# A change to a kernel

A Trainium2 kernel in Tile. Each change is traced through the code before it is run; then its result is given, and at the end why.

## The inputs

The reference program's inputs, by name, type and shape:

~~~text
x: float32 [2, 1024, 256]
ctx_1024: float32 [2, 77, 256]
mask_BxSxS2_ik1: int32 [2, 1024, 77]
L0_attn_Wq: float32 [256, 256]
L0_attn_Wk: float32 [256, 256]
L0_attn_Wv: float32 [256, 256]
L0_attn_rel_table: float32 [511, 16]
L0_attn_gamma: float32 [256]
L0_attn_beta: float32 [256]
L0_xattn_Wq: float32 [16, 256, 16]
L0_xattn_Wk: float32 [16, 256, 16]
L0_xattn_Wv: float32 [16, 256, 16]
L0_xattn_Wu: float32 [256, 256]
L0_xattn_bu: float32 [256]
L0_ffn_W1: float32 [8, 256, 1024]
L0_ffn_b1: float32 [8, 1024]
L0_ffn_W2: float32 [8, 1024, 256]
L0_ffn_b2: float32 [8, 256]
L0_ffn_gate_W: float32 [256, 8]
L0_ffn_shared_W: float32 [256, 256]
L0_ffn_shared_b: float32 [256]
L0_ffn_gamma: float32 [256]
L0_ffn_beta: float32 [256]
~~~

## The kernel

This version passes the check below. Parts that the changes do not touch are left out, as marked.

~~~python
from contextlib import ExitStack
import concourse.bass as bass
import concourse.tile as tile
from concourse import mybir
from concourse.masks import make_identity
from concourse._compat import with_exitstack
F32 = mybir.dt.float32
I32 = mybir.dt.int32
AF = mybir.ActivationFunctionType
ALU = mybir.AluOpType
AX = mybir.AxisListType
P = 128
B = 2
S = 1024
D = 256
H = 16
DH = 16
N = B * S
NT = N // P
QT = S // P
NG = 4
T2 = 77
E = 8
HID = 1024
NH = HID // P
LAG = 10
TS = 256
NTE = (2 * N + E * (TS - 1)) // TS
NS = NTE * TS // P
FLAT = 510
M_TAB = 1016
@with_exitstack
def decoder_kernel(
# ... lines 34 to 36 left out
    context: bass.AP,
    mask: bass.AP,
    a_wq: bass.AP,
    a_wk: bass.AP,
    a_wv: bass.AP,
    a_relT: bass.AP,
    a_gamma: bass.AP,
    a_beta: bass.AP,
    c_wq: bass.AP,
    c_wk: bass.AP,
    c_wv: bass.AP,
    c_wu: bass.AP,
    c_bu: bass.AP,
    f_w1: bass.AP,
# ... lines 51 to 59 left out
):
    nc = tc.nc
    const = ctx.enter_context(tc.tile_pool(name="const", bufs=1))
    small = ctx.enter_context(tc.tile_pool(name="small", bufs=4))
    work = ctx.enter_context(tc.tile_pool(name="work", bufs=2))
    psum = ExitStack()
    ctx.enter_context(psum)
    def banks(name, bufs):
        return psum.enter_context(tc.tile_pool(name=name, bufs=bufs, space=bass.MemoryType.PSUM))
    ps2, ps1 = banks("ps2a", 3), banks("ps1a", 2)
    def big(name):
        return ps2.tile([P, 2, 512], F32, tag="big", name=name)
    def one(name):
        return ps1.tile([P, 512], F32, tag="one", name=name)
    flip = [0]
    def evacuate(dst, src):
        flip[0] ^= 1
        if flip[0]:
            nc.vector.tensor_copy(dst, src)
        else:
            nc.scalar.copy(dst, src)
    dram = ctx.enter_context(tc.tile_pool(name="dram", bufs=1, space=bass.MemoryType.DRAM))
    xnd = dram.tile([N, D], F32, name="xnd")
    pairs = dram.tile([2 * N, D], F32, name="pairs")
    xs = const.tile([P, NT, D], F32, name="xs")
    xf = x.rearrange("b s d -> (b s) d")
    outf = out.rearrange("b s d -> (b s) d")
    for c in range(4):
        nc.sync.dma_start(
            out=xs[:, 4 * c : 4 * c + 4, :],
            in_=xf[512 * c : 512 * c + 512, :].rearrange("(t p) d -> p t d", p=P),
        )
    def load_rows(src, name, cols, pool=const):
        t = pool.tile([P, 2, cols], F32, name=name)
        nc.scalar.dma_start(out=t, in_=src.rearrange("(kc p) f -> p kc f", p=P))
        return t
    def load_bcast(src, name):
        t = const.tile([P, D], F32, name=name)
        nc.gpsimd.dma_start(out=t, in_=src.rearrange("(o d) -> o d", o=1).to_broadcast([P, D]))
        return t
    ident = const.tile([P, P], F32, name="ident")
    make_identity(nc, ident)
    own, extra, use = [], [], []
    i32 = ident.rearrange("p (g r) -> p g r", r=32)
    for i in range(2):
        rows = [const.tile([P, 1], F32, name=f"{n}{i}") for n in ("own", "extra", "use")]
        nc.vector.tensor_reduce(rows[0], i32[:, :, DH * i : DH * i + DH], AX.XY, ALU.add)
        nc.vector.tensor_reduce(rows[1], i32[:, :, DH * (1 - i)], AX.X, ALU.add)
        nc.vector.tensor_tensor(rows[2], rows[0], rows[1], ALU.add)
        for all_, row in zip((own, extra, use), rows):
            all_.append(row)
    nhalf = const.tile([P, NT], F32, name="nhalf")
    nc.gpsimd.memset(nhalf, -0.5)
    def norm_scale(mv, n, eps):
        r = small.tile([P, NT], F32, tag="rstd", name="rstd")
        nc.vector.tensor_scalar(r[:, :n], mv[:, :, 1], eps, None, ALU.add)
        nc.gpsimd.tensor_tensor(r[:, :n], r[:, :n], nhalf[:, :n], ALU.pow)
        return r
    def stats(src, n):
        st = small.tile([P, NT, 6], F32, tag="bnst", name="bnst")
        mv = small.tile([P, NT, 2], F32, tag="bnmv", name="bnmv")
        for t in range(n):
            nc.vector.bn_stats(st[:, t, :], src[:, t, :])
            nc.vector.bn_aggr(mv[:, t, :], st[:, t, :])
        return mv[:, :n, :]
    def normalized(c, live=None):
        src = xs[:, 4 * c : 4 * c + 4, :]
        mv = stats(src, 4)
        r = norm_scale(mv, 4, 1e-5)
        if live is not None:
            nc.vector.tensor_tensor(r[:, :4], r[:, :4], live, ALU.mult)
        xn = work.tile([P, 4, D], F32, tag="xn", name="xn")
        for t in range(4):
            nc.vector.tensor_scalar(
                xn[:, t, :], src[:, t, :], mv[:, t, 0:1], r[:, t : t + 1], ALU.subtract, ALU.mult
            )
        return xn
    def transposed(xn, dst):
        pt = big("pxT")
        for kc in range(2):
            for t in range(4):
                nc.tensor.transpose(
                    pt[:, kc, t * P : (t + 1) * P], xn[:, t, kc * P : (kc + 1) * P], ident
                )
        evacuate(dst, pt)
    def normalized_T(c, dst):
        transposed(normalized(c), dst)
    def add_rows(c, row):
        src = xs[:, 4 * c : 4 * c + 4, :]
        nc.gpsimd.tensor_tensor(src, src, row.unsqueeze(1).to_broadcast([P, 4, D]), ALU.add)
    def affine_residual(o, dst, c, gamma, eps):
        mv = stats(o, 4)
        r = norm_scale(mv, 4, eps)
        for t in range(4):
            nc.vector.scalar_tensor_tensor(
                o[:, t, :], o[:, t, :], mv[:, t, 0:1], gamma, ALU.subtract, ALU.mult
            )
        for t in range(4):
            nc.vector.scalar_tensor_tensor(
                dst[:, t, :], o[:, t, :], r[:, t : t + 1], xs[:, 4 * c + t, :], ALU.mult, ALU.add
            )
    xnT = const.tile([P, 2, N], F32, name="xnT")
    keep = ExitStack()
    kp = keep.enter_context(tc.tile_pool(name="keep", bufs=1))
    bias_o = kp.tile([P, B, QT, D], F32, name="bias_o")
    att = ExitStack()
    at1 = att.enter_context(tc.tile_pool(name="at1", bufs=1))
    at2 = att.enter_context(tc.tile_pool(name="at2", bufs=2))
    first = ExitStack()
    fst = first.enter_context(tc.tile_pool(name="fst", bufs=1))
    wv = load_rows(a_wv, "wv", D, fst)
    wqk = {}
    for name, src in (("wq", a_wq), ("wk", a_wk)):
        raw = load_rows(src, f"{name}raw", D, fst)
        w = at1.tile([P, 2, 2, 4, 2, DH], F32, name=f"{name}2")
        for kc in range(2):
            for G in range(2):
                nc.gpsimd.tensor_copy(
                    w[:, kc, G],
                    raw[:, kc, P * G : P * G + P].rearrange("p (i h d) -> p h i d", i=2, h=4),
                )
        wqk[name] = w.rearrange("p kc g h i d -> p kc (g h i d)")
    gamma_a = load_bcast(a_gamma, "gamma_a")
    beta_a = load_bcast(a_beta, "beta_a")
    def load_heads(src, name, pool):
        t = pool.tile([P, 2, H, DH], F32, name=name)
        for kc in range(2):
            nc.sync.dma_start(
                out=t[:, kc, :, :], in_=src[:, kc * P : (kc + 1) * P, :].rearrange("h p k -> p h k")
            )
        return t.rearrange("p kc h k -> p kc (h k)")
    cx = fst.tile([P, B, D], F32, name="cx")
    for b in range(B):
        nc.sync.dma_start(out=cx[:T2, b, :], in_=context[b])
    mk = fst.tile([P, NT, T2], I32, name="mk")
    nc.sync.dma_start(out=mk, in_=mask.rearrange("b (t p) k -> p (b t) k", p=P))
    cwk = load_heads(c_wk, "cwk", fst)
    cwv = load_heads(c_wv, "cwv", fst)
    cwq = load_heads(c_wq, "cwq", const)
    cwu = const.tile([P, 2, D], F32, name="cwu")
    nc.sync.dma_start(out=cwu, in_=c_wu.rearrange("(kc p) f -> p kc f", p=P))
    bu = load_bcast(c_bu, "bu")
    fgw = load_rows(f_gate, "fgw", E)
    tab = fst.tile([P, M_TAB], F32, name="tab")
    rows = fst.tile([16, FLAT + 8], F32, name="rows")
    nc.scalar.dma_start(out=rows[:, : FLAT + 1], in_=a_relT)
    nc.vector.tensor_copy(
        rows[:, FLAT + 1 :], rows[:, FLAT : FLAT + 1].to_broadcast([16, 7])
    )
    for a in range(8):
        nc.gpsimd.dma_start(
            out=tab[16 * a : 16 * a + 16, : FLAT + 1], in_=rows[:, a : a + FLAT + 1]
        )
    nc.vector.tensor_copy(
        tab[:, FLAT + 1 :], tab[:, FLAT : FLAT + 1].to_broadcast([P, M_TAB - FLAT - 1])
    )
    vaug = at1.tile([P, QT, H, 32, B], F32, name="vaug")
    nc.gpsimd.memset(vaug, 0.0)
    nc.gpsimd.memset(vaug.rearrange("p k h r b -> p (k h) r b")[:, :, DH, :], 1.0)
    shifts = {}
    for i in range(2):
        for qb in range(2):
            m = at1.tile([P, 4, NG, 32], F32, name=f"shift{i}{qb}")
            nc.gpsimd.memset(m, 0.0)
            shifts[i, qb] = m
    for c in range(4):
        normalized_T(c, xnT[:, :, 512 * c : 512 * c + 512])
        add_rows(c, beta_a)
        b, k0 = c // 2, 4 * (c % 2)
        pv = big("pv").rearrange("p a (t f) -> p (a t) f", f=D)
        for t in range(4):
            for kc in range(2):
                nc.tensor.matmul(
                    pv[:, t, :],
                    lhsT=xnT[:, kc, (4 * c + t) * P : (4 * c + t + 1) * P],
                    rhs=wv[:, kc, :],
# ... lines 236 to 238 left out
        evacuate(
            vaug[:, k0 : k0 + 4, :, 0:DH, b],
            pv.rearrange("p t (h d) -> p t h d", h=H),
        )
    pf = one("pflat")
    for kt in range(QT):
        nc.tensor.matmul(
            pf,
            lhsT=tab[:, FLAT : FLAT + P],
            rhs=vaug[:, kt, :, 0:DH, :],
            start=(kt == 0),
            stop=(kt == QT - 1),
        )
    pf = pf.rearrange("p (h d b) -> p h d b", b=B, d=DH)
    for g in range(NG):
        if 960 - 64 * (4 * g + 3) >= FLAT:
            for b in range(B):
                evacuate(
                    bias_o[:, b, :, 64 * g : 64 * g + 64].rearrange(
                        "p t (h d) -> p t h d", h=4
                    ),
                    pf[:, 4 * g : 4 * g + 4, :, b].unsqueeze(1).to_broadcast([P, QT, 4, DH]),
                )
            continue
        pb = big("pb")
        bT = fst.tile([P, S], F32, tag="bT", name="bT", bufs=2)
        bq = bT.rearrange("p (qd qm) -> p qd qm", qm=16)
        for half in range(2):
            flat = 960 - 64 * (4 * g + 3) + 512 * half >= FLAT
            for kt in range(QT):
                for hh in range(4):
                    h = 4 * g + hh
                    m0 = FLAT if flat else 8 * kt + 960 - 64 * h + 512 * half
                    nc.tensor.matmul(
                        pb[32 * hh : 32 * hh + 32, half, : 1 if flat else 512],
                        lhsT=vaug[:, kt, h, 0:DH, :].rearrange("p d b -> p (d b)"),
                        rhs=tab[:, m0 : m0 + (1 if flat else 512)],
                        start=(kt == 0),
                        stop=(kt == QT - 1),
                    )
            src = (
                pb[:, half, 0:1].unsqueeze(2).to_broadcast([P, 64, 8])
                if flat
                else pb[:, half, :].rearrange("p (m r) -> p r m", r=64)[:, ::-1, :]
            )
            evacuate(bq[:, :, 8 * half : 8 * half + 8], src)
        pbt = big("pbt").rearrange("p a (t f) -> p (a t) f", f=P)
        for qt in range(QT):
            nc.tensor.transpose(pbt[:, qt, :], bT[:, qt * P : (qt + 1) * P], ident)
        pbt = pbt.rearrange("p t (h d b) -> p t h d b", h=4, b=B)
        for b in range(B):
            evacuate(
                bias_o[:, b, :, 64 * g : 64 * g + 64].rearrange("p t (h d) -> p t h d", h=4),
                pbt[:, :, :, :, b],
            )
    mb = const.tile([P, NT, T2], F32, name="mb")
    live = const.tile([P, NT], F32, name="live")
    nc.vector.tensor_scalar(mb, mk, 0, -1000000000.0, ALU.is_equal, ALU.mult)
    nc.vector.tensor_reduce(live, mb, AX.X, ALU.max)
    nc.vector.tensor_scalar(live, live, 0.0, None, ALU.is_ge)
    hsel = const.tile([P, 4], F32, name="hsel")
    nc.vector.tensor_reduce(
        hsel, ident.rearrange("p (a j r) -> p j a r", a=2, j=4), AX.XY, ALU.add
    )
    nc.vector.tensor_scalar(hsel, hsel, 0.25, None, ALU.mult)
    cxT = fst.tile([P, 2, B, T2], F32, name="cxT")
    pc = big("pc")
    for kc in range(2):
        for b in range(B):
            nc.tensor.transpose(
                pc[:, kc, b * T2 : (b + 1) * T2],
                cx[:T2, b, kc * P : (kc + 1) * P],
                ident[:T2, :T2],
            )
    evacuate(cxT.rearrange("p kc b t -> p kc (b t)"), pc[:, :, : B * T2])
    kbd = const.tile([P, 2, B, 4, T2], F32, name="kbd")
    for G in range(2):
        pk = one("pk")
        for kc in range(2):
            nc.tensor.matmul(
                pk[:, : B * T2],
                lhsT=cwk[:, kc, P * G : P * G + P],
                rhs=cxT[:, kc, :, :].rearrange("p b t -> p (b t)"),
                start=(kc == 0),
                stop=(kc == 1),
            )
        for j in range(4):
            nc.vector.tensor_scalar(
                kbd[:, G, :, j, :],
                pk[:, : B * T2].rearrange("p (b t) -> p b t", b=B),
                hsel[:, j : j + 1],
                None,
                ALU.mult,
            )
    vx = const.tile([P, B, H, 2, DH], F32, name="vx")
    nc.gpsimd.memset(vx, 0.0)
    for b in range(B):
        pv = one("pcv")
        for kc in range(2):
            nc.tensor.matmul(
                pv[:T2, :D],
                lhsT=cxT[:, kc, b, :],
                rhs=cwv[:, kc, :],
                start=(kc == 0),
                stop=(kc == 1),
            )
        for i in range(2):
            nc.vector.tensor_copy(
                vx[:T2, b, i::2, i, :],
                pv[:T2, :D].rearrange("p (h i d) -> p i h d", i=2, d=DH)[:, i, :, :],
            )
    first.close()
    atp = att.enter_context(tc.tile_pool(name="atp", bufs=12))
    halves = [(b, g, qb) for b in range(B) for g in range(NG) for qb in range(2)]
    units = {}
    outs = {}
    def project(w, name, j):
        b, G = w // 2, w % 2
        cols = slice(512 * j, 512 * j + 512)
        pp = one("pp")
        for kc in range(2):
            nc.tensor.matmul(
                pp,
                lhsT=wqk[name][:, kc, P * G : P * G + P],
                rhs=xnT[:, kc, b * S + 512 * j : b * S + 512 * j + 512],
                start=(kc == 0),
                stop=(kc == 1),
            )
        if name == "wq":
            if j == 0:
                units[w, "q"] = at2.tile([P, S], F32, tag="qc", name=f"qc{w}")
            nc.scalar.copy(units[w, "q"][:, cols], pp)
            return
        for i in range(2):
            if j == 0:
                units[w, "k", i] = at2.tile([P, S], F32, tag=f"kT{i}", name=f"kT{i}_{w}")
            nc.vector.tensor_scalar(
                units[w, "k", i][:, cols], pp, own[i][:, 0:1], extra[i][:, 0:1], ALU.mult, ALU.add
            )
    pieces = [("wk", 0), ("wq", 0), ("wk", 1), ("wq", 1)]
    for piece in pieces:
        project(0, *piece)
    psum.close()
    ring = banks("ring", 8)
    def one(name):
        return ring.tile([P, 512], F32, tag="one", name=name)
    largest = {}
    def stream_a(n, hh):
        h, r = n // 8, n % 8
        b, g, qb = halves[h]
        if h not in largest:
            largest[h] = at2.tile([P, 4, 4, 2], F32, tag="mx", name=f"mx{h}", bufs=3)
        qt, kh = r // 2, r % 2
        s = one("sA")
        r0, q0 = 32 * hh, 512 * qb + P * qt
        nc.tensor.matmul(
            s,
            lhsT=units[h // 4, "q"][r0 : r0 + 32, q0 : q0 + P],
            rhs=units[h // 4, "k", g % 2][r0 : r0 + 32, 512 * kh : 512 * kh + 512],
            start=True,
            stop=True,
        )
        nc.vector.tensor_reduce(
            largest[h][:, qt, hh : hh + 1, kh], s, AX.X, ALU.max
        )
    shifted = {}
    def shift_queries(h):
        b, g, qb = halves[h]
        i = g % 2
        shift = shifts[i, qb]
        nc.vector.tensor_reduce(
            shift[:, :, :, DH * (1 - i)], largest.pop(h), AX.X, ALU.max, negate=True
        )
        qh = at2.tile([P, 512], F32, tag="qB", name=f"qB{h}")
        pm = one("pm")
        for t in range(4):
            nc.tensor.transpose(
                pm[:, P * t : P * t + P], shift[:, t, :, :].rearrange("p h r -> p (h r)"), ident
            )
        nc.vector.scalar_tensor_tensor(
            qh,
            units[h // 4, "q"][:, 512 * qb : 512 * qb + 512],
            use[i][:, 0:1],
            pm,
            ALU.mult,
            ALU.add,
        )
        shifted[h] = qh
    powers = {}
    def stream_b(m, hh):
        h, kt = m // 8, m % 8
        b, g, qb = halves[h]
        r0 = 32 * hh
        s = one("sB")
        nc.tensor.matmul(
            s,
            lhsT=units[h // 4, "k", g % 2][r0 : r0 + 32, kt * P : (kt + 1) * P],
            rhs=shifted[h][r0 : r0 + 32, :],
            start=True,
            stop=True,
        )
        powers[m, hh] = atp.tile([P, 512], F32, tag="pt", name="pt")
        nc.scalar.activation(powers[m, hh], s, AF.Exp, scale=1.0 / 16.0)
    sums = {}
    def times_v(m):
        h, kt = m // 8, m % 8
        b, g, qb = halves[h]
        av = one("av")
        for hh in range(4):
            nc.tensor.matmul(
                av[32 * hh : 32 * hh + 32, :],
                lhsT=vaug[:, kt, 4 * g + hh, :, b],
                rhs=powers.pop((m, hh)),
                start=True,
                stop=True,
            )
        if kt == 0:
            sums[h] = atp.tile([P, 512], F32, tag="avs", name=f"avs{h}", bufs=2)
            nc.scalar.copy(sums[h], av)
            return
        part = atp.tile([P, 512], F32, tag="part", name=f"part{m}", bufs=3)
        nc.scalar.copy(part, av)
        nc.gpsimd.tensor_tensor(sums[h], sums[h], part, ALU.add)
    def collect(h):
        b, g, qb = halves[h]
        if (b, qb) not in outs:
            outs[b, qb] = kp.tile([P, 4, D], F32, tag="o", name=f"o{b}{qb}", bufs=3)
        o, avs = outs[b, qb], sums.pop(h)
        rs = small.tile([P, 4, 4], F32, tag="rs", name="rs")
        po = one("po").rearrange("p (t f) -> p t f", f=P)
        for t in range(4):
            nc.tensor.transpose(po[:, t, :], avs[:, t * P : (t + 1) * P], ident)
        po = po.rearrange("p t (h r) -> p t h r", r=32)
        nc.vector.reciprocal(rs, po[:, :, :, DH])
        nc.vector.tensor_tensor(
            o[:, :, 64 * g : 64 * g + 64].rearrange("p t (h d) -> p t h d", h=4),
            po[:, :, :, 0:DH],
            rs.unsqueeze(3).to_broadcast([P, 4, 4, DH]),
            ALU.mult,
        )
        og = o[:, :, 64 * g : 64 * g + 64]
        nc.gpsimd.tensor_tensor(
            og, og, bias_o[:, b, 4 * qb : 4 * qb + 4, 64 * g : 64 * g + 64], ALU.add
        )
        if g == NG - 1:
            c = 2 * b + qb
            affine_residual(o, xs[:, 4 * c : 4 * c + 4, :], c, gamma_a, 1e-3)
    steps = 8 * len(halves)
    turns = [("a", 0), ("b", 1), ("a", 2), ("b", 3), ("b", 0), ("a", 1), ("b", 2), ("a", 3)]
    with tc.manual_schedule(engines={nc.tensor.engine}):
        for n in range(steps + LAG + 4):
            m = n - LAG
            w, r = n // 32, n % 32
            if w + 1 < 2 * B and r in range(12, 28, 4):
                project(w + 1, *pieces[(r - 12) // 4])
            if n % 8 == 1 and 8 < n < steps + 8:
                shift_queries(n // 8 - 1)
            for stream, hh in turns:
                if stream == "a" and n < steps:
                    stream_a(n, hh)
                if stream == "b" and 0 <= m < steps:
                    stream_b(m, hh)
            if 1 <= m <= steps:
                times_v(m - 1)
            if m % 8 == 3 and 0 < m < steps + 8 and m // 8 >= 1:
                collect(m // 8 - 1)
    att.close()
    psum.close()
    ps2, ps1 = banks("ps2", 3), banks("ps1", 2)
    def one(name):
        return ps1.tile([P, 512], F32, tag="one", name=name)
    logits = const.tile([P, NT, E], F32, name="logits")
    with tc.tile_pool(name="cr2", bufs=2) as cr2:
        qxs, probs, PTs = {}, {}, {}
        def queries(c):
            cols = slice(512 * c, 512 * c + 512)
            transposed(normalized(c, live[:, 4 * c : 4 * c + 4]), xnT[:, :, cols])
            add_rows(c, bu)
            qxs[c] = cr2.tile([P, 2, 512], F32, tag="qx", name=f"qx{c}")
            pq = big("pq")
            for G in range(2):
                for kc in range(2):
                    nc.tensor.matmul(
                        pq[:, G, :],
                        lhsT=cwq[:, kc, P * G : P * G + P],
                        rhs=xnT[:, kc, cols],
                        start=(kc == 0),
                        stop=(kc == 1),
                    )
            nc.scalar.copy(qxs[c], pq)
        def scores(i):
            c, t = i // 4, i % 4
            b = c // 2
            st = cr2.tile([P, H, T2], F32, tag="st", name=f"st{i}", bufs=4)
            off = mb[:, i, :].unsqueeze(1).unsqueeze(1).to_broadcast([P, 2, 4, T2])
            for G in range(2):
                s = big("sC")
                for f in range(2):
                    nc.tensor.matmul(
                        s[:, f, : 4 * T2],
                        lhsT=qxs[c][64 * f : 64 * f + 64, G, P * t : P * t + P],
                        rhs=kbd[64 * f : 64 * f + 64, G, b, :, :].rearrange("p j t -> p (j t)"),
# ... lines 541 to 549 left out
            cm = small.tile([P, H], F32, tag="cm", name="cm")
# ... lines 551 to 555 left out
            cs = small.tile([P, H], F32, tag="cs", name="cs")
# ... lines 557 to 560 left out
        def turn(i):
            c, t = i // 4, i % 4
            if t == 0:
                PTs[c] = cr2.tile([P, H, 512], F32, tag="PT", name=f"PT{c}")
            st = probs.pop(i)
            for G in range(2):
                pp = big("ppT").rearrange("p a (h f) -> p (a h) f", f=P)
                for h in range(8):
                    nc.tensor.transpose(pp[:T2, h, :], st[:, 8 * G + h, :], ident)
                nc.scalar.copy(
                    PTs[c][:T2, 8 * G : 8 * G + 8, P * t : P * t + P], pp[:T2, :, :]
                )
        def attend(c):
            b = c // 2
            PT = PTs.pop(c)
            oT = cr2.tile([P, 2, 512], F32, tag="oT", name=f"oT{c}")
# ... lines 577 to 636 left out
    wmoe = ctx.enter_context(tc.tile_pool(name="wmoe", bufs=3))
    with tc.tile_pool(name="ff1", bufs=1) as ff1, ExitStack() as later:
        srt = ExitStack()
        fs = srt.enter_context(tc.tile_pool(name="fs", bufs=1))
# ... lines 641 to 646 left out
        b2 = ff1.tile([E, D], F32, name="b2")
        nc.scalar.dma_start(out=b2, in_=f_b2)
        b1 = ff1.tile([E * NH, P], F32, name="b1")
        nc.scalar.dma_start(out=b1, in_=f_b1.rearrange("e (hc p) -> (e hc) p", p=P))
        b1T = ff1.tile([P, E * NH], F32, name="b1T")
# ... lines 652 to 654 left out
        rank = ff1.tile([P, E], F32, name="rank")
        for e in range(E):
            nc.gpsimd.memset(rank[:, e : e + 1], float(E - e))
        def counted(name, pattern, base, mult, shape):
            i = ff1.tile(shape, I32, name=f"{name}_i")
            nc.gpsimd.iota(i, pattern=pattern, base=base, channel_multiplier=mult)
            f = ff1.tile(shape, F32, name=name)
            nc.gpsimd.tensor_copy(f, i)
            return f
# ... lines 664 to 667 left out
        ones = ff1.tile([P, P], F32, name="ones")
        nc.gpsimd.memset(ones, 1.0)
        before = ff1.tile([P, P], F32, name="before")
# ... lines 671 to 675 left out
        def gt(name):
            return ff1.tile(shape, F32, name=name)
        def g1(name):
            return ff1.tile([P, NT], F32, name=name)
        def over(v):
            return v.unsqueeze(2).to_broadcast(shape)
# ... lines 682 to 689 left out
        hots = ff1.tile([P, 2, NT, E], F32, name="hots")
        tops = ff1.tile([P, 2, NT], F32, name="tops")
# ... lines 692 to 703 left out
        acca = ff1.tile([P, NT + 9, E], F32, name="acca")
        accb = ff1.tile([P, NT + 9, E], F32, name="accb")
        nc.gpsimd.memset(acca, 0.0)
        nc.gpsimd.memset(accb, 0.0)
        taken = ff1.tile(shape, F32, name="taken")
        nc.vector.tensor_tensor(taken, hots[:, 0], hots[:, 1], ALU.add)
        nc.vector.tensor_copy(acca[:, 9:, :], taken)
        src, dst = acca, accb
# ... lines 712 to 717 left out
        total = ff1.tile([P, E], F32, name="total")
# ... lines 719 to 725 left out
        fill8 = ff1.tile([P, E, E], F32, name="fill8")
# ... lines 727 to 732 left out
        nta = ff1.tile([P, 4 + E], F32, name="nta")
        ntb = ff1.tile([P, 4 + E], F32, name="ntb")
        ntile = ff1.tile([P, E], F32, name="ntile")
# ... lines 736 to 739 left out
        src, dst = nta, ntb
# ... lines 741 to 744 left out
        first = ff1.tile([P, E], F32, name="first")
# ... lines 746 to 749 left out
        sel = ff1.tile([P, 2, NT, E], F32, name="sel")
# ... lines 751 to 753 left out
        slot = ff1.tile([P, 2, NT], F32, name="slot")
        nc.vector.tensor_reduce(slot, sel, AX.X, ALU.add)
        slot_i = ff1.tile([P, 2, NT], I32, name="slot_i")
        part_i = ff1.tile([P, 2, 2, NT], I32, name="part_i")
        part = ff1.tile([P, 2, 2, NT], F32, name="part")
# ... lines 759 to 767 left out
        hi_hot = fs.tile([P, 2 * NT, NS], F32, name="hi_hot")
        given = fs.tile([P, 2 * NT, 2, NS], F32, name="given")
        lo_hot = fs.tile([P, 2 * NT, P], F32, name="lo_hot")
        flat = [P, 2 * NT, NS]
# ... lines 772 to 808 left out
        pair = ff1.tile([P, NS], F32, name="pair")
# ... lines 810 to 815 left out
        to_row = ff1.tile([P, NS], I32, name="to_row")
        from_row = ff1.tile([P, NS], I32, name="from_row")
        nc.vector.tensor_copy(to_row, pair)
        nc.vector.tensor_scalar(from_row, to_row, N - 1, None, ALU.bitwise_and)
        by = ff1.tile([P, NS], F32, name="by")
        nc.vector.tensor_copy(by, pinv[:, NS : 2 * NS])
        past = fs.tile([P, NTE, E], F32, name="past")
# ... lines 823 to 828 left out
        owner = ff1.tile([P, NTE], F32, name="owner")
        nc.vector.tensor_reduce(owner, past, AX.X, ALU.add)
        nc.vector.tensor_scalar(owner, owner, float(E - 1), None, ALU.min)
        owner_i = ff1.tile([P, NTE], I32, name="owner_i")
# ... lines 833 to 839 left out
        b1x = fs.tile([P, NTE, NH, E], F32, name="b1x")
# ... lines 841 to 846 left out
        b1s = ff1.tile([P, NTE, NH], F32, name="b1s")
# ... lines 848 to 853 left out
        acc = ff1.tile([P, NT, D], F32, name="acc")
# ... lines 855 to 871 left out
        def biases(c):
# ... lines 873 to 878 left out
            cT = ff1.tile([E, 4, P], F32, tag="cT", name="cT", bufs=2)
# ... lines 880 to 888 left out
        ff2 = later.enter_context(tc.tile_pool(name="ff2", bufs=2))
        def fetch(i):
            e = nc.sync.value_load(owner_i[0:1, i : i + 1], min_val=0, max_val=E - 1)
            w1 = wmoe.tile([P, 2, HID], F32, tag="w1", name=f"w1_{i}")
# ... lines 893 to 895 left out
            w2 = wmoe.tile([P, NH, D], F32, tag="w2", name=f"w2_{i}")
# ... lines 897 to 899 left out
            xg = ff2.tile([P, 2, D], F32, tag="xg", name=f"xg_{i}", bufs=3)
# ... lines 901 to 910 left out
        def first_layer(i, w1, xg):
# ... lines 912 to 917 left out
            xgT = ff2.tile([P, 2, TS], F32, tag="xgT", name=f"xgT_{i}")
            nc.vector.tensor_copy(xgT, px)
            hT = ff2.tile([P, NH, TS], F32, tag="hT", name=f"hT_{i}")
# ... lines 921 to 936 left out
        def second_layer(i, w2, hT):
            po = one("po2").rearrange("p (s f) -> p s f", s=2)
            y = ff2.tile([P, 2, D], F32, tag="y", name=f"y_{i}")
# ... lines 940 to 972 left out
        for c in range(4):
            a4 = acc[:, 4 * c : 4 * c + 4, :]
            for i in range(2):
                r0 = N * i + 512 * c
                yt = ff2.tile([P, 4, D], F32, tag="yt", name=f"yt_{c}{i}", bufs=4)
# ... lines 978 to 985 left out
_INS = [
# ... lines 987 to 992 left out
def kernel(**inputs):
# ... lines 994 to 1000 left out
    for name in _INS:
# ... lines 1002 to 1006 left out
        args.append(
            nc.dram_tensor(
# ... lines 1009 to 1011 left out
    args.append(nc.dram_tensor("out_0_dram", (B, S, D), F32, kind="ExternalOutput").ap())
# ... lines 1013 to 1017 left out
~~~

## The check

Each version is built for the chip and then run in the instruction-level simulator with its race detector on. The run must end, and the outputs must be finite and agree with the reference within bounds. A version can fail by a data race, a semaphore race, a deadlock, NaN or inf, wrong values, a read of memory that it has not written, or a refusal by the build. The simulator fills memory that was never written with NaN and refuses most reads of bytes that still belong to an earlier tile. Tile gives a tile its slot at its first write; tiles of one tag take their slots in the order in which the code first writes them, while other ready work may be reordered; a deadlock over slots is found when the kernel is built.

## Change 1, to the kernel above

~~~diff
--- before.py
+++ after.py
@@ -66,11 +66,9 @@
     ctx.enter_context(psum)
     def banks(name, bufs):
         return psum.enter_context(tc.tile_pool(name=name, bufs=bufs, space=bass.MemoryType.PSUM))
-    ps2, ps1 = banks("ps2a", 3), banks("ps1a", 2)
-    def big(name):
-        return ps2.tile([P, 2, 512], F32, tag="big", name=name)
+    ring = banks("ring", 8)
     def one(name):
-        return ps1.tile([P, 512], F32, tag="one", name=name)
+        return ring.tile([P, 512], F32, tag="one", name=name)
     flip = [0]
     def evacuate(dst, src):
         flip[0] ^= 1
@@ -84,7 +82,7 @@
     xs = const.tile([P, NT, D], F32, name="xs")
     xf = x.rearrange("b s d -> (b s) d")
     outf = out.rearrange("b s d -> (b s) d")
-    for c in range(4):
+    def load_x(c):
         nc.sync.dma_start(
             out=xs[:, 4 * c : 4 * c + 4, :],
             in_=xf[512 * c : 512 * c + 512, :].rearrange("(t p) d -> p t d", p=P),
@@ -142,8 +140,6 @@
                     pt[:, kc, t * P : (t + 1) * P], xn[:, t, kc * P : (kc + 1) * P], ident
                 )
         evacuate(dst, pt)
-    def normalized_T(c, dst):
-        transposed(normalized(c), dst)
     def add_rows(c, row):
         src = xs[:, 4 * c : 4 * c + 4, :]
         nc.gpsimd.tensor_tensor(src, src, row.unsqueeze(1).to_broadcast([P, 4, D]), ALU.add)
@@ -167,152 +163,175 @@
     at2 = att.enter_context(tc.tile_pool(name="at2", bufs=2))
     first = ExitStack()
     fst = first.enter_context(tc.tile_pool(name="fst", bufs=1))
+    def load_heads(src, name, pool, eng):
+        t = pool.tile([P, 2, H, DH], F32, name=name)
+        for kc in range(2):
+            eng.dma_start(
+                out=t[:, kc, :, :], in_=src[:, kc * P : (kc + 1) * P, :].rearrange("h p k -> p h k")
+            )
+        return t.rearrange("p kc h k -> p kc (h k)")
+    vaug = at1.tile([P, QT, H, 32, B], F32, name="vaug")
+    nc.vector.memset(vaug[:, : QT // 2], 0.0)
+    nc.gpsimd.memset(vaug[:, QT // 2 :], 0.0)
+    load_x(0)
+    raws = {name: load_rows(src, f"{name}raw", D, fst) for name, src in (("wk", a_wk), ("wq", a_wq))}
+    load_x(1)
+    cx = fst.tile([P, B, D], F32, name="cx")
+    for b in range(B):
+        nc.sync.dma_start(out=cx[:T2, b, :], in_=context[b])
+    cwk = load_heads(c_wk, "cwk", fst, nc.scalar)
+    cwv = load_heads(c_wv, "cwv", fst, nc.scalar)
     wv = load_rows(a_wv, "wv", D, fst)
+    load_x(2)
+    load_x(3)
+    mk = fst.tile([P, NT, T2], I32, name="mk")
+    nc.sync.dma_start(out=mk, in_=mask.rearrange("b (t p) k -> p (b t) k", p=P))
+    cwq = load_heads(c_wq, "cwq", const, nc.sync)
+    cwu = const.tile([P, 2, D], F32, name="cwu")
+    nc.sync.dma_start(out=cwu, in_=c_wu.rearrange("(kc p) f -> p kc f", p=P))
     wqk = {}
-    for name, src in (("wq", a_wq), ("wk", a_wk)):
-        raw = load_rows(src, f"{name}raw", D, fst)
+    for name, raw in raws.items():
         w = at1.tile([P, 2, 2, 4, 2, DH], F32, name=f"{name}2")
-        for kc in range(2):
-            for G in range(2):
+        for G in range(2):
+            for kc in range(2):
                 nc.gpsimd.tensor_copy(
                     w[:, kc, G],
                     raw[:, kc, P * G : P * G + P].rearrange("p (i h d) -> p h i d", i=2, h=4),
                 )
         wqk[name] = w.rearrange("p kc g h i d -> p kc (g h i d)")
+    nc.gpsimd.memset(vaug.rearrange("p k h r b -> p (k h) r b")[:, :, DH, :], 1.0)
+    tab = at1.tile([P, M_TAB], F32, name="tab")
+    flat_of = at1.tile([P, 1], F32, name="flat_of")
+    for a in range(8):
+        nc.scalar.dma_start(out=flat_of[16 * a : 16 * a + 16, :], in_=a_relT[:, FLAT : FLAT + 1])
+    nc.vector.tensor_copy(tab[:, FLAT - 7 :], flat_of.to_broadcast([P, M_TAB - FLAT + 7]))
+    for a in range(8):
+        nc.gpsimd.dma_start(
+            out=tab[16 * a : 16 * a + 16, : FLAT + 1 - a], in_=a_relT[:, a : FLAT + 1]
+        )
     gamma_a = load_bcast(a_gamma, "gamma_a")
     beta_a = load_bcast(a_beta, "beta_a")
-    def load_heads(src, name, pool):
-        t = pool.tile([P, 2, H, DH], F32, name=name)
-        for kc in range(2):
-            nc.sync.dma_start(
-                out=t[:, kc, :, :], in_=src[:, kc * P : (kc + 1) * P, :].rearrange("h p k -> p h k")
-            )
-        return t.rearrange("p kc h k -> p kc (h k)")
-    cx = fst.tile([P, B, D], F32, name="cx")
-    for b in range(B):
-        nc.sync.dma_start(out=cx[:T2, b, :], in_=context[b])
-    mk = fst.tile([P, NT, T2], I32, name="mk")
-    nc.sync.dma_start(out=mk, in_=mask.rearrange("b (t p) k -> p (b t) k", p=P))
-    cwk = load_heads(c_wk, "cwk", fst)
-    cwv = load_heads(c_wv, "cwv", fst)
-    cwq = load_heads(c_wq, "cwq", const)
-    cwu = const.tile([P, 2, D], F32, name="cwu")
-    nc.sync.dma_start(out=cwu, in_=c_wu.rearrange("(kc p) f -> p kc f", p=P))
     bu = load_bcast(c_bu, "bu")
     fgw = load_rows(f_gate, "fgw", E)
-    tab = fst.tile([P, M_TAB], F32, name="tab")
-    rows = fst.tile([16, FLAT + 8], F32, name="rows")
-    nc.scalar.dma_start(out=rows[:, : FLAT + 1], in_=a_relT)
-    nc.vector.tensor_copy(
-        rows[:, FLAT + 1 :], rows[:, FLAT : FLAT + 1].to_broadcast([16, 7])
-    )
-    for a in range(8):
-        nc.gpsimd.dma_start(
-            out=tab[16 * a : 16 * a + 16, : FLAT + 1], in_=rows[:, a : a + FLAT + 1]
-        )
-    nc.vector.tensor_copy(
-        tab[:, FLAT + 1 :], tab[:, FLAT : FLAT + 1].to_broadcast([P, M_TAB - FLAT - 1])
-    )
-    vaug = at1.tile([P, QT, H, 32, B], F32, name="vaug")
-    nc.gpsimd.memset(vaug, 0.0)
-    nc.gpsimd.memset(vaug.rearrange("p k h r b -> p (k h) r b")[:, :, DH, :], 1.0)
-    shifts = {}
+    shifts = []
     for i in range(2):
-        for qb in range(2):
-            m = at1.tile([P, 4, NG, 32], F32, name=f"shift{i}{qb}")
-            nc.gpsimd.memset(m, 0.0)
-            shifts[i, qb] = m
-    for c in range(4):
-        normalized_T(c, xnT[:, :, 512 * c : 512 * c + 512])
+        m = at1.tile([P, 4, NG, 32], F32, name=f"shift{i}")
+        nc.vector.memset(m, 0.0)
+        shifts.append(m)
+    def turn_tokens(c):
+        xn = normalized(c)
         add_rows(c, beta_a)
-        b, k0 = c // 2, 4 * (c % 2)
-        pv = big("pv").rearrange("p a (t f) -> p (a t) f", f=D)
-        for t in range(4):
+        for kc in range(2):
+            pt = one("pxT")
+            for t in range(4):
+                nc.tensor.transpose(
+                    pt[:, t * P : (t + 1) * P], xn[:, t, kc * P : (kc + 1) * P], ident
+                )
+            dst = xnT[:, kc, 512 * c : 512 * c + 512]
+            if kc == 0 and c < 2:
+                nc.vector.tensor_copy(dst, pt)
+            else:
+                nc.scalar.copy(dst, pt)
+    def values(c, u):
+        b, k0 = c // 2, 4 * (c % 2) + 2 * u
+        pv = one("pv").rearrange("p (t f) -> p t f", f=D)
+        for t in range(2):
+            tt = 4 * c + 2 * u + t
             for kc in range(2):
                 nc.tensor.matmul(
                     pv[:, t, :],
-                    lhsT=xnT[:, kc, (4 * c + t) * P : (4 * c + t + 1) * P],
+                    lhsT=xnT[:, kc, tt * P : (tt + 1) * P],
                     rhs=wv[:, kc, :],
                     start=(kc == 0),
                     stop=(kc == 1),
                 )
-        evacuate(
-            vaug[:, k0 : k0 + 4, :, 0:DH, b],
-            pv.rearrange("p t (h d) -> p t h d", h=H),
-        )
-    pf = one("pflat")
-    for kt in range(QT):
+        nc.scalar.copy(
+            vaug[:, k0 : k0 + 2, :, 0:DH, b], pv.rearrange("p t (h d) -> p t h d", h=H)
+        )
+    vsum = at1.tile([P, H, DH, B], F32, name="vsum")
+    def add_values():
+        nc.gpsimd.tensor_tensor(vsum, vaug[:, 0, :, 0:DH, :], vaug[:, 1, :, 0:DH, :], ALU.add)
+        for kt in range(2, QT):
+            nc.gpsimd.tensor_tensor(vsum, vsum, vaug[:, kt, :, 0:DH, :], ALU.add)
+    def flat_bias():
+        pf = one("pflat")
         nc.tensor.matmul(
             pf,
             lhsT=tab[:, FLAT : FLAT + P],
-            rhs=vaug[:, kt, :, 0:DH, :],
-            start=(kt == 0),
-            stop=(kt == QT - 1),
-        )
-    pf = pf.rearrange("p (h d b) -> p h d b", b=B, d=DH)
-    for g in range(NG):
-        if 960 - 64 * (4 * g + 3) >= FLAT:
-            for b in range(B):
-                evacuate(
-                    bias_o[:, b, :, 64 * g : 64 * g + 64].rearrange(
-                        "p t (h d) -> p t h d", h=4
-                    ),
-                    pf[:, 4 * g : 4 * g + 4, :, b].unsqueeze(1).to_broadcast([P, QT, 4, DH]),
-                )
-            continue
-        pb = big("pb")
-        bT = fst.tile([P, S], F32, tag="bT", name="bT", bufs=2)
-        bq = bT.rearrange("p (qd qm) -> p qd qm", qm=16)
-        for half in range(2):
-            flat = 960 - 64 * (4 * g + 3) + 512 * half >= FLAT
-            for kt in range(QT):
-                for hh in range(4):
-                    h = 4 * g + hh
-                    m0 = FLAT if flat else 8 * kt + 960 - 64 * h + 512 * half
-                    nc.tensor.matmul(
-                        pb[32 * hh : 32 * hh + 32, half, : 1 if flat else 512],
-                        lhsT=vaug[:, kt, h, 0:DH, :].rearrange("p d b -> p (d b)"),
-                        rhs=tab[:, m0 : m0 + (1 if flat else 512)],
-                        start=(kt == 0),
-                        stop=(kt == QT - 1),
+            rhs=vsum.rearrange("p h d b -> p (h d b)"),
+            start=True,
+            stop=True,
+        )
+        pf = pf.rearrange("p (h d b) -> p h d b", b=B, d=DH)
+        for g in range(NG):
+            if 960 - 64 * (4 * g + 3) >= FLAT:
+                for b in range(B):
+                    nc.scalar.copy(
+                        bias_o[:, b, :, 64 * g : 64 * g + 64].rearrange(
+                            "p t (h d) -> p t h d", h=4
+                        ),
+                        pf[:, 4 * g : 4 * g + 4, :, b].unsqueeze(1).to_broadcast([P, QT, 4, DH]),
                     )
-            src = (
-                pb[:, half, 0:1].unsqueeze(2).to_broadcast([P, 64, 8])
-                if flat
-                else pb[:, half, :].rearrange("p (m r) -> p r m", r=64)[:, ::-1, :]
-            )
-            evacuate(bq[:, :, 8 * half : 8 * half + 8], src)
-        pbt = big("pbt").rearrange("p a (t f) -> p (a t) f", f=P)
-        for qt in range(QT):
-            nc.tensor.transpose(pbt[:, qt, :], bT[:, qt * P : (qt + 1) * P], ident)
+    bTs = {}
+    def bias_half(g, half):
+        if half == 0:
+            bTs[g] = at1.tile([P, S], F32, tag="bT", name=f"bT{g}")
+        bq = bTs[g].rearrange("p (qd qm) -> p qd qm", qm=16)
+        flat = 960 - 64 * (4 * g + 3) + 512 * half >= FLAT
+        pb = one("pb")
+        for kt in range(QT):
+            for hh in range(4):
+                h = 4 * g + hh
+                m0 = FLAT if flat else 8 * kt + 960 - 64 * h + 512 * half
+                nc.tensor.matmul(
+                    pb[32 * hh : 32 * hh + 32, : 1 if flat else 512],
+                    lhsT=vaug[:, kt, h, 0:DH, :].rearrange("p d b -> p (d b)"),
+                    rhs=tab[:, m0 : m0 + (1 if flat else 512)],
+                    start=(kt == 0),
+                    stop=(kt == QT - 1),
+                )
+        src = (
+            pb[:, 0:1].unsqueeze(2).to_broadcast([P, 64, 8])
+            if flat
+            else pb.rearrange("p (m r) -> p r m", r=64)[:, ::-1, :]
+        )
+        nc.scalar.copy(bq[:, :, 8 * half : 8 * half + 8], src)
+    def bias_turn(g, u):
+        pbt = one("pbt").rearrange("p (t f) -> p t f", f=P)
+        for t in range(4):
+            nc.tensor.transpose(
+                pbt[:, t, :], bTs[g][:, (4 * u + t) * P : (4 * u + t + 1) * P], ident
+            )
         pbt = pbt.rearrange("p t (h d b) -> p t h d b", h=4, b=B)
         for b in range(B):
-            evacuate(
-                bias_o[:, b, :, 64 * g : 64 * g + 64].rearrange("p t (h d) -> p t h d", h=4),
+            nc.scalar.copy(
+                bias_o[:, b, 4 * u : 4 * u + 4, 64 * g : 64 * g + 64].rearrange(
+                    "p t (h d) -> p t h d", h=4
+                ),
                 pbt[:, :, :, :, b],
             )
     mb = const.tile([P, NT, T2], F32, name="mb")
     live = const.tile([P, NT], F32, name="live")
-    nc.vector.tensor_scalar(mb, mk, 0, -1000000000.0, ALU.is_equal, ALU.mult)
-    nc.vector.tensor_reduce(live, mb, AX.X, ALU.max)
-    nc.vector.tensor_scalar(live, live, 0.0, None, ALU.is_ge)
     hsel = const.tile([P, 4], F32, name="hsel")
-    nc.vector.tensor_reduce(
-        hsel, ident.rearrange("p (a j r) -> p j a r", a=2, j=4), AX.XY, ALU.add
-    )
-    nc.vector.tensor_scalar(hsel, hsel, 0.25, None, ALU.mult)
     cxT = fst.tile([P, 2, B, T2], F32, name="cxT")
-    pc = big("pc")
-    for kc in range(2):
-        for b in range(B):
-            nc.tensor.transpose(
-                pc[:, kc, b * T2 : (b + 1) * T2],
-                cx[:T2, b, kc * P : (kc + 1) * P],
-                ident[:T2, :T2],
-            )
-    evacuate(cxT.rearrange("p kc b t -> p kc (b t)"), pc[:, :, : B * T2])
     kbd = const.tile([P, 2, B, 4, T2], F32, name="kbd")
-    for G in range(2):
+    vx = const.tile([P, B, H, 2, DH], F32, name="vx")
+    nc.vector.memset(vx, 0.0)
+    def context_turn():
+        nc.vector.tensor_reduce(
+            hsel, ident.rearrange("p (a j r) -> p j a r", a=2, j=4), AX.XY, ALU.add
+        )
+        nc.vector.tensor_scalar(hsel, hsel, 0.25, None, ALU.mult)
+        pc = one("pc").rearrange("p (kc f) -> p kc f", kc=2)
+        for kc in range(2):
+            for b in range(B):
+                nc.tensor.transpose(
+                    pc[:, kc, b * T2 : (b + 1) * T2],
+                    cx[:T2, b, kc * P : (kc + 1) * P],
+                    ident[:T2, :T2],
+                )
+        nc.scalar.copy(cxT.rearrange("p kc b t -> p kc (b t)"), pc[:, :, : B * T2])
+    def context_keys(G):
         pk = one("pk")
         for kc in range(2):
             nc.tensor.matmul(
@@ -323,16 +342,12 @@
                 stop=(kc == 1),
             )
         for j in range(4):
-            nc.vector.tensor_scalar(
+            nc.scalar.mul(
                 kbd[:, G, :, j, :],
                 pk[:, : B * T2].rearrange("p (b t) -> p b t", b=B),
                 hsel[:, j : j + 1],
-                None,
-                ALU.mult,
-            )
-    vx = const.tile([P, B, H, 2, DH], F32, name="vx")
-    nc.gpsimd.memset(vx, 0.0)
-    for b in range(B):
+            )
+    def context_values(b):
         pv = one("pcv")
         for kc in range(2):
             nc.tensor.matmul(
@@ -343,12 +358,14 @@
                 stop=(kc == 1),
             )
         for i in range(2):
-            nc.vector.tensor_copy(
+            nc.scalar.copy(
                 vx[:T2, b, i::2, i, :],
                 pv[:T2, :D].rearrange("p (h i d) -> p i h d", i=2, d=DH)[:, i, :, :],
             )
-    first.close()
-    atp = att.enter_context(tc.tile_pool(name="atp", bufs=12))
+    def mask_bias():
+        nc.vector.tensor_scalar(mb, mk, 0, -1000000000.0, ALU.is_equal, ALU.mult)
+        nc.vector.tensor_reduce(live, mb, AX.X, ALU.max)
+        nc.vector.tensor_scalar(live, live, 0.0, None, ALU.is_ge)
     halves = [(b, g, qb) for b in range(B) for g in range(NG) for qb in range(2)]
     units = {}
     outs = {}
@@ -376,12 +393,6 @@
                 units[w, "k", i][:, cols], pp, own[i][:, 0:1], extra[i][:, 0:1], ALU.mult, ALU.add
             )
     pieces = [("wk", 0), ("wq", 0), ("wk", 1), ("wq", 1)]
-    for piece in pieces:
-        project(0, *piece)
-    psum.close()
-    ring = banks("ring", 8)
-    def one(name):
-        return ring.tile([P, 512], F32, tag="one", name=name)
     largest = {}
     def stream_a(n, hh):
         h, r = n // 8, n % 8
@@ -405,7 +416,7 @@
     def shift_queries(h):
         b, g, qb = halves[h]
         i = g % 2
-        shift = shifts[i, qb]
+        shift = shifts[i]
         nc.vector.tensor_reduce(
             shift[:, :, :, DH * (1 - i)], largest.pop(h), AX.X, ALU.max, negate=True
         )
@@ -462,7 +473,7 @@
     def collect(h):
         b, g, qb = halves[h]
         if (b, qb) not in outs:
-            outs[b, qb] = kp.tile([P, 4, D], F32, tag="o", name=f"o{b}{qb}", bufs=3)
+            outs[b, qb] = kp.tile([P, 4, D], F32, tag="o", name=f"o{b}{qb}", bufs=2)
         o, avs = outs[b, qb], sums.pop(h)
         rs = small.tile([P, 4, 4], F32, tag="rs", name="rs")
         po = one("po").rearrange("p (t f) -> p t f", f=P)
@@ -485,10 +496,42 @@
             affine_residual(o, xs[:, 4 * c : 4 * c + 4, :], c, gamma_a, 1e-3)
     steps = 8 * len(halves)
     turns = [("a", 0), ("b", 1), ("a", 2), ("b", 3), ("b", 0), ("a", 1), ("b", 2), ("a", 3)]
+    between = {
+        0: [lambda: values(0, 0)],
+        1: [lambda: values(0, 1), lambda: turn_tokens(2)],
+        2: [lambda: values(1, 0)],
+        3: [lambda: values(1, 1), lambda: turn_tokens(3)],
+        4: [lambda: values(2, 0)],
+        5: [lambda: values(2, 1)],
+        6: [lambda: values(3, 0)],
+        7: [lambda: values(3, 1), add_values, mask_bias],
+        20: [lambda: bias_half(2, 0)],
+        22: [lambda: bias_half(2, 1), flat_bias],
+        24: [lambda: bias_turn(2, 0), lambda: bias_turn(2, 1)],
+        26: [lambda: bias_half(3, 0)],
+        28: [lambda: bias_half(3, 1)],
+        30: [lambda: bias_turn(3, 0), lambda: bias_turn(3, 1)],
+    }
     with tc.manual_schedule(engines={nc.tensor.engine}):
+        turn_tokens(0)
+        project(0, "wk", 0)
+        project(0, "wq", 0)
+        turn_tokens(1)
+        project(0, "wk", 1)
+        project(0, "wq", 1)
+        context_turn()
+        for G in range(2):
+            context_keys(G)
+        for b in range(B):
+            context_values(b)
         for n in range(steps + LAG + 4):
             m = n - LAG
             w, r = n // 32, n % 32
+            for job in between.get(n, []):
+                job()
+            if n == 9:
+                first.close()
+                atp = att.enter_context(tc.tile_pool(name="atp", bufs=12))
             if w + 1 < 2 * B and r in range(12, 28, 4):
                 project(w + 1, *pieces[(r - 12) // 4])
             if n % 8 == 1 and 8 < n < steps + 8:
@@ -505,6 +548,8 @@
     att.close()
     psum.close()
     ps2, ps1 = banks("ps2", 3), banks("ps1", 2)
+    def big(name):
+        return ps2.tile([P, 2, 512], F32, tag="big", name=name)
     def one(name):
         return ps1.tile([P, 512], F32, tag="one", name=name)
     logits = const.tile([P, NT, E], F32, name="logits")
~~~

### Trace

1. The diff in order.
- PSUM: `ps2a`/`ps1a` give way to `ring`, tag `one`, 8 slots of one 2 KiB bank; `big` goes and returns after the stream.
- x: the load loop becomes `load_x(c)`; `normalized_T` goes.
- Loads: reordered, `load_heads` gains `eng`, and `vaug` is zeroed in halves by Vector and GpSimd.
- `tab` moves to `at1`, filled from `flat_of` and `a_relT`; `rows` goes.
- `shifts` shrinks from four tiles to two.
- The token loop becomes `turn_tokens` and `values`; `vsum`/`add_values` is new.
- Bias work becomes `flat_bias`, `bias_half`, `bias_turn`; `bT` moves to `at1`, one slot.
- Context and mask work becomes functions; `kbd` is written by `nc.scalar.mul`.
- `first.close()` and `atp` move to n == 9; tag `o` drops to 2 slots.
- `between` places jobs by n; the prologue enters the manual schedule.

2. PSUM and `big`. The first function that calls `big` is now `transposed`, first called by `queries`, after the new `def big`. Every earlier tile is `one`, [P, 512] F32 = 2048 bytes, one bank; eight fill PSUM. `pc` becomes [P, 2, 256], and two contexts use 2 × 77 = 154 columns of each 256. `pv` holds two groups of 256 columns; t = 0 finishes kc = 1 before t = 1 starts, so the second start clears only bits of a finished group, which the Trainium skill's PSUM page makes harmless.

3. Loads. `load_x` is called for 0, 1, 2, 3, so all of `xs` is written before `turn_tokens`. `gamma_a`, `beta_a`, `wv`, `cwk`, `cwv` and `cx` are all loaded above the stream. In `turn_tokens`, `normalized(c)` reads `xs` before `add_rows` changes it, the old order, and the tracked dependency holds the add back.

4. Is `tab` complete? The copy fills columns 503 to 1015: 1016 − 510 + 7 = 513 on both sides. DMA a writes columns 0 to 510 − a from `a_relT[:, a:511]`, width 511 − a. For a = 0 that is 0 to 510; for a = 7 it is 0 to 503, with 504 on holding the last value. Each column m holds element min(m + a, 510), as before. Largest read: h = 8, kt = 7: 56 + 448 + 512 = 1016, the exact width.

5. Values and `vsum`. Jobs (0,0) to (3,1) all appear, n = 0 to 7. For (3,1): b = 1, k0 = 6, tt = 14, 15. The first `times_v` is at m = 1, n = 11, after all of them. `add_values` follows `values(3, 1)` at n = 7 and sums eight tiles in SBUF, legal for GpSimd. The flat columns do not depend on kt, so one product with the sum equals the old eight up to rounding.

6. Projections and tokens. `project(0, ..., 0)` reads `xnT` columns 0 to 511 after `turn_tokens(0)`; half 1 follows `turn_tokens(1)`. Unit 2, the first with b = 1, projects at n = 44, after `turn_tokens(3)` at n = 3. `xn` has two slots; turn 2 needs the transposes of turn 0, earlier on the PE.

7. Pool lives. Last `fst` users: `wv` at n = 7, `mk` in `mask_bias` at n = 7, `cx`/`cxT` in the prologue. The close is at n = 9, and the first `pt` write is at n = 10. `bT3` is first written by the copy at n = 26, after both `bias_turn(2, *)` at n = 24, so its single slot is free in PE order. No slot cycle shows.

8. Two shifts and two `o` slots. Halves 0 and 1 share i = 0; each rewrites the same columns, the other columns stay zero, and the transposes of half 0 precede the rewrite by tracked dependency. `o10` is first written in `collect(8)`; `o00` is last used in `collect(6)`, which calls `affine_residual`. Two slots suffice.

9. Space and operands. `at1` grows by tab 4064 + flat_of 32 (padded) + vsum 2048 + bT 4096 − shifts 4096 = 6144 bytes, `o` shrinks by 4096: net 2048. The visible streaming-phase total is about 206,000 bytes against about 208 KiB, so the visible tiles fit. `hsel[:, j : j + 1]` as a ScalarE multiplier is the per-partition scale the Trainium skill's ScalarE page allows.

10. Who writes `bias_o`, and when is it first read? The split: 960 − 64·(4g + 3) is 768, 512, 256, 0 for g = 0 to 3, so g = 0 and 1 are written only by `flat_bias`, and g = 2 and 3 only by `bias_turn`. The `between` entry is `22: [lambda: bias_half(2, 1), flat_bias]`, and the others are at 24 and 30.
The read is in `collect`: `nc.gpsimd.tensor_tensor(og, og, bias_o[:, b, 4 * qb : 4 * qb + 4, 64 * g : 64 * g + 64], ALU.add)`. Its condition is `m % 8 == 3 and 0 < m < steps + 8 and m // 8 >= 1`. At n = 13, m = 3 and m // 8 = 0, so it is skipped. At n = 21, m = 11: 11 % 8 = 3 and 11 // 8 = 1, so `collect(0)` runs with b = 0, g = 0, qb = 0.
Jobs for n = 22 run one trip later. So `collect(0)` reads `bias_o[:, 0, 0:4, 0:64]` before any instruction that writes any part of `bias_o` has been issued.

11. Could scheduling put the write first? Dependencies follow the order of the code: the read comes first, and the later scalar copy becomes a write after a read, which must wait for it. No schedule supplies the bias. In the old code all evacuations into `bias_o` stood above the stream. The later reads are covered: `collect(1)` at n = 29 and `collect(2)` at n = 37 follow n = 22, `collect(4)` at n = 53 follows the turns at n = 24, and `collect(6)` at n = 69 follows those at n = 30.

12. Weighing. One fault is found, and it is certain on every schedule: `bias_o` is read at n = 21 and first written at n = 22. The tile has not even had a first write, so the likely report is a read of unwritten memory; NaN in the output is the less likely form, since the read itself comes first. The forecast is a failure by unwritten read.

Verdict before the run: it reads memory that it has not written, or goes out of bounds (chance of passing: 4 in 100).

### Result

The version read memory that it had not written, or went out of bounds.

~~~text
RuntimeError: Attempt to read data for sbuf tensor bias_o_95 (id: 16) accessed memory that's uninitialized
~~~

## Trying a fix

Step 10 of the trace found this fault: bias_o_95 in the message is the tile `bias_o`, read by `collect(0)` at n = 21 before `flat_bias` at n = 22. The repair must issue `flat_bias` after `add_values` and before n = 21; the entry at 20 already exists.

~~~diff
--- before.py
+++ after.py
@@ -506,6 +506,6 @@
         6: [lambda: values(3, 0)],
         7: [lambda: values(3, 1), add_values, mask_bias],
-        20: [lambda: bias_half(2, 0)],
-        22: [lambda: bias_half(2, 1), flat_bias],
+        20: [lambda: bias_half(2, 0), flat_bias],
+        22: [lambda: bias_half(2, 1)],
         24: [lambda: bias_turn(2, 0), lambda: bias_turn(2, 1)],
         26: [lambda: bias_half(3, 0)],
~~~

At n = 20 `vsum` is already summed by the code of n = 7, and `flat_bias` writes the g = 0 and g = 1 columns for both batches before `collect(0)`. The later reads at n = 53 and 69 still follow their turns. One more `ring` tile at n = 20 is a small slot risk, since its scalar copies depend on nothing later, and no SBUF is added. A second fault hidden behind the first remains the main risk. Chance of passing: 88 in 100.

The patched version passed the check.

The pass confirms that `bias_o` is written before its first read; the patched version was not run on a chip. It cures the fault by moving one call and adds no wait beyond that placement. It gives up only the later place of `flat_bias`. The cause's "before n = 21" is too strict: `for job in between.get(n, []):` stands above `collect`, so by the code an entry at any n from 8 to 21, or one at 7 behind `add_values`, would also put the write before the read.

## Why change 1 failed

The deciding rule comes from Tile's tracking of accesses in code order: a write placed after a read waits for that read and cannot feed it. Before the change, the evacuations above the stream protected this add. A chip would be harmed (not run): the code makes it add whatever bytes lie there to `o`, which feeds the residual in `xs`.

The trace in hindsight. The forecast was right, and by the real cause. Step 10 decided it by splitting the writers of `bias_o` by g and setting the trip of the first read against the trip of the write. Step 11 closed the way out through scheduling. Recounted, and they hold: the `tab` fill of 513 columns and its last read ending at 504 + 512 = 1016, net growth of 2048 bytes, and later collects at n = 29, 37, 53 and 69. The patched version's pass leaves the other doubts about `tab`, the single `bT` slot, two `o` slots, two shifts and space without a fault in the check. The trace named no second fault, and the run showed none.

To carry over. When setup work is spread over the trips of a pipelined loop, compute for each column group of its result the trip of its write and the trip of its first read, and confirm that the write stands earlier in the code.
